# A change to a kernel

A Trainium2 kernel in raw Bass. Each change is traced through the code before it is run; then its result is given, and at the end why.

## The inputs

From the reference program:

~~~python
kernel_name = 'mk_prb_d1_jaxref_r4_67fb46'
~~~

The reference program's inputs, by name, type and shape:

~~~text
L0_attn_x: float32 [16, 512, 256]
L0_attn_Wq: float32 [256, 256]
L0_attn_bq: float32 [256]
L0_attn_Wk: float32 [256, 256]
L0_attn_bk: float32 [256]
L0_attn_Wv: float32 [256, 256]
L0_attn_bv: float32 [256]
L0_attn_Wo: float32 [256, 256]
L0_attn_bo: float32 [256]
L0_ffn_gate_weight: float32 [16, 256]
L0_ffn_expert_up: float32 [16, 256, 128]
L0_ffn_expert_down: float32 [16, 128, 256]
L0_ffn_shared_up: float32 [256, 512]
L0_ffn_shared_down: float32 [512, 256]
~~~

## The kernel

This version passes the check below. Parts that the changes do not touch are left out, as marked.

~~~python
from contextlib import ExitStack
import concourse.bass as bass
from concourse import mybir
F32 = mybir.dt.float32
F32R = mybir.dt.float32r
U32 = mybir.dt.uint32
ALU = mybir.AluOpType
ACT = mybir.ActivationFunctionType
AX_X = mybir.AxisListType.X
P = 128
N_GROUP = 4
ROUTED_SCALING = 2.5
# ... lines 13 to 32 left out
):
    B, S, D = x.shape
    E, _, I = expert_up.shape
    T = B * S
    KD = D // P
    SUB = S // P
# ... lines 39 to 48 left out
    PAIR = 2 * SUB
    assert KD == 2 and SUB == 4 and GE == 4 and SH == 4 and B % 4 == 0 and I == P and B == E
# ... lines 51 to 66 left out
    with ExitStack() as ctx:
        def sb(name, shape, dt=F32):
            return ctx.enter_context(nc.sbuf_tensor(name, shape, dt))
        def sem(name):
            return ctx.enter_context(nc.semaphore(name))
        bank = [ctx.enter_context(nc.psum_tensor(f"bank{i}", [P, 512], F32)) for i in range(8)]
# ... lines 73 to 76 left out
        earlier = sb("earlier", [P, P], F32R)
        ones_wide = sb("ones_wide", [P, P], F32R)
# ... lines 79 to 91 left out
        bq_col = sb("bq_col", [P, KD])
        bq1_col = sb("bq1_col", [P, KD])
# ... lines 94 to 106 left out
        we_raw = sb("we_raw", [P, 2, UPW + D])
        x_in = sb("x_in", [P, 2, SUB, D])
        stats = sb("stats", [P, SUB, 6])
# ... lines 110 to 115 stand in the diff
        xt_h = sb("xt_h", [P, KD, S], F32R)
        xt_l = sb("xt_l", [P, KD, S], F32R)
        k_t1 = sb("k_t1", [P, SUB, ROW])
# ... lines 119 to 121 left out
        q_f = sb("q_f", [P, KD, S])
        q_t1 = sb("q_t1", [P, KD, S])
        q_h = sb("q_h", [P, KD, S], F32R)
# ... lines 125 to 128 left out
        PW = D + 2
        p_f = sb("p_f", [P, KD, PW])
        p_h = sb("p_h", [P, KD, PW], F32R)
        p_l = sb("p_l", [P, KD, PW], F32R)
        rz = sb("rz", [P, SUB])
        attn_out = sb("attn_out", [P, 2, SUB, D])
        GP = PAIR * N_GROUP
        r_exp = sb("r_exp", [P, PAIR, E])
        r_den = sb("r_den", [P, PAIR, E])
        score = sb("score", [P, PAIR, E])
        g_hi = sb("g_hi", [P, GP, 2])
        g_lo = sb("g_lo", [P, GP, 2])
        g_top = sb("g_top", [P, GP])
        g_mid = sb("g_mid", [P, GP])
        g_low = sb("g_low", [P, GP])
        g_second = sb("g_second", [P, GP])
# ... lines 145 to 148 left out
        g_in_r = sb("g_in_r", [P, PAIR, N_GROUP], F32R)
        run = [sb(f"run{i}", [P, 4 + PAIR, N_GROUP]) for i in range(3)]
        run_all = sb("run_all", [P, 1 + PAIR, N_GROUP], F32R)
# ... lines 152 to 158 left out
        slot = sb("slot", [P, PAIR, N_GROUP])
# ... lines 160 to 178 left out
        def reused(t, shape, at=0, partitions=P):
# ... lines 180 to 187 left out
        w_raw = reused(attn_out, (4, KD, D))
        woT = reused(q_t1, (KD, D))
        gate_raw = reused(q_t1, (1, D), KD * D, E)[:, 0]
        bv_wide = reused(q_t1, (KD, P), (KD + 1) * D)
        earlier_f = reused(k_f, (1, P))[:, 0]
        ones_wide_f = reused(k_f, (1, P), P)[:, 0]
        bo_all = reused(q_f, (1, D))[:, 0]
        ebo_f = reused(q_f, (1, D), D, 1)[:, 0]
# ... lines 196 to 200 left out
        shift = reused(q_t1, (N_GROUP - 1, 2, NT))
        over = reused(k_f, (N_GROUP, NT))
        jumped = reused(q_f, (1, TILES), 0, 1)[:, 0]
        group_f = reused(q_f, (1, TILES), TILES, 1)[:, 0]
# ... lines 205 to 207 left out
        f_acc = reused(x_in, (8, D))[:, 0:2]
        f_out = reused(x_in, (8, D))[:, 2:4]
        f_x = reused(x_in, (8, D))[:, 4:6]
        f_y = reused(x_in, (8, D))[:, 6:8]
        f_got = reused(attn_out, (2, 4, D))
# ... lines 213 to 215 left out
        hidw = reused(q_f, (2, GE, I))
        ht_h = reused(q_h, (2, GE, P))
        ht_l = reused(q_l, (2, GE, P))
        def sems(*names):
            return [sem(n) for n in names]
# ... lines 221 to 225 left out
        consts_made, const_step, waits_met, consts_cast, bias_ready = sems(
            "consts_made", "const_step", "waits_met", "consts_cast", "bias_ready")
        turned, turned_hi, turned_lo, wo_copied = sems("turned", "turned_hi", "turned_lo", "wo_copied")
        folded, folded_hi, folded_lo, bvo_ready, ebo_step = sems(
# ... lines 230 to 237 stand in the diff
        q_done, q_exp, q_ready, q_hi, q_lo = sems("q_done", "q_exp", "q_ready", "q_hi", "q_lo")
        m_done, m_hi, m_lo, ksum_done, ksum_ready = sems("m_done", "m_hi", "m_lo", "ksum_done", "ksum_ready")
        p_done, p_ready, p_hi, p_lo = sems("p_done", "p_ready", "p_hi", "p_lo")
        c_done, rz_ready, attn_ready = sems("c_done", "rz_ready", "attn_ready")
        route_exp, front_step, front_ready, rank_done, rank_read, back_step, route_ready = sems(
            "route_exp", "front_step", "front_ready", "rank_done", "rank_read", "back_step", "route_ready")
        normed_stored = [sem(f"normed_stored{i}") for i in range(4)]
        attn_stored = [sem(f"attn_stored{i}") for i in range(2)]
        scattered = [sem(f"scattered{i}") for i in range(4)]
        counted, plan_step, pad_ready, padded, fourth_turned, plan_ready, rows_known = sems(
# ... lines 248 to 252 left out
        fx_done, fx_hi, fx_ready = sems("fx_done", "fx_hi", "fx_ready")
        up_done, silu_ready, weighted = sems("up_done", "silu_ready", "weighted")
        ht_done, ht_hi, ht_ready, down_done = sems("ht_done", "ht_hi", "ht_ready", "down_done")
        y_ready = sem("y_ready")
        y_stored = [sem(f"y_stored{i}") for i in range(2)]
        sums_made, sum_ready, f_ready = sems("sums_made", "sum_ready", "f_ready")
        out_stored = [sem(f"out_stored{i}") for i in range(2)]
        def wait(eng, s, value):
            if isinstance(value, int) and value <= 0:
                return
            eng.wait_ge(s, value)
        def bare(eng):
            eng.sem_inc(waits_met, 1)
        def later(at, d):
            k, r = at
            return k + (r + d) // 4, (r + d) % 4
        def idx(at):
            return 4 * at[0] + at[1]
        def half(at):
            return 2 * at[0] + at[1] // 2
# ... lines 273 to 277 left out
        def split3(dst, pairs, start=True, stop=True):
            n = 3 * len(pairs)
            k = 0
            for ah, al, bh, bl in pairs:
                for a, b in ((ah, bh), (ah, bl), (al, bh)):
                    last = nc.tensor.matmul(dst, a, b, start=start and k == 0, stop=stop and k == n - 1)
                    k += 1
            return last
# ... lines 286 to 298 left out
        assert TILES % 4 == 0 and NT % 4 == 0
# ... lines 300 to 339 left out
        FRONT_STEPS = 19
# ... lines 341 to 345 left out
        def _(sp):
            def load_x(at):
                c = idx(at)
                wait(sp, xn_ready, c - 1)
                sp.dma_start(x_in[:, at[1] % 2], batch_of(x_rows, c)).then_inc(x_loaded[at[1] % 2], 16)
# ... lines 351 to 383 left out
            def round_(at, before, now, more_x):
# ... lines 385 to 388 left out
                if before:
                    b = later(at, -1)
                    wait(sp, attn_ready, SUB * (idx(b) + 1))
                    sp.dma_start(batch_of(partial_b, idx(b)), attn_out[:, b[1] % 2]
                                 ).then_inc(attn_stored[b[1] % 2], 16)
                    if at[1] % 2 == 0:
                        for d in (-2, -1):
                            b = later(at, d)
                            wait(sp, route_ready, half(at))
                            sp.dma_start(batch_of(normed_b, idx(b)), xn[:, b[1]]).then_inc(normed_stored[b[1]], 16)
# ... lines 399 to 413 left out
            for r in range(4):
                sp.wait_ge(normed_stored[r], 16 * (B // 4))
# ... lines 416 to 425 left out
            def sparse_path():
                for r in range(4):
                    sp.wait_ge(scattered[r], 2 * SUB * 16 * (B // 4))
# ... lines 429 to 483 left out
        def _(pool):
            G = nc.gpsimd
            for t in (ident, earlier_f, ones_wide_f):
                G.memset(t[:, :], 1.0).then_inc(const_step, 1)
            G.memset(lower[:, :, :], 1.0).then_inc(const_step, 1)
            pool.wait_ge(const_step, 4)
            G.affine_select(out=ident[:, :], in_=ident[:, :], compare_op=ALU.is_equal, fill=0.0, base=0,
                            pattern=[[-1, P]], channel_multiplier=1).then_inc(consts_made, 1)
            G.affine_select(out=earlier_f[:, :], in_=earlier_f[:, :], compare_op=ALU.is_gt, fill=0.0, base=0,
                            pattern=[[1, P]], channel_multiplier=-1).then_inc(consts_made, 1)
            G.affine_select(out=lower[:, :, :], in_=lower[:, :, :], compare_op=ALU.is_gt, fill=0.0, base=0,
                            pattern=[[1, N_GROUP], [-1, N_GROUP]], channel_multiplier=0).then_inc(consts_made, 1)
            for t, step, chan in ((expert_iota, 1, 0), (region_i, REGION, 0), (pad_i, REGION, 1), (step128_i, P, 0),
                                  (tile_i, 1, 0)):
                G.iota(t[:, :], pattern=[[step, t.shape[1]]], base=0, channel_multiplier=chan
                       ).then_inc(consts_made, 1)
            G.memset(minus_half[:, :], -0.5).then_inc(consts_made, 1)
            G.memset(ones_r[:, :].bitcast(F32), 1.0).then_inc(consts_made, 1)
            G.memset(zero_rows[:, :], 0.0).then_inc(consts_made, 1)
            def expert_rest(slot, par, value):
                pool.wait_ge(expert_hi, value)
                hi = we_h[:, bass.ds(slot, 1), :].rearrange("p o w -> p (o w)")
                lo = we_l[:, bass.ds(slot, 1), :].rearrange("p o w -> p (o w)")
                G.tensor_tensor(lo, we_raw[:, par], hi.bitcast(F32), ALU.subtract).then_inc(expert_lo, 1)
            def moments(at):
                c = idx(at)
                pool.wait_ge(moments_ready, c + 1)
# ... lines 511 to 518 stand in the diff
                bare(pool)
                for s in subs:
                    for first_or_second in range(2):
                        t = (at[1] % 2) * SUB + s
                        G.indirect_dma_start(
                            out=by_group[:, :], in_=xn[:, at[1], s, :], in_offset=None,
                            out_offset=bass.IndirectOffsetOnAxis(ap=slots_now[:, first_or_second, t:t + 1], axis=0)
                        ).then_inc(scattered[at[1]], 16)
            def body(at, before, now, after):
                c = idx(at)
                if after:
                    moments(later(at, 1))
                if not now and not before:
                    for j in range(SH):
                        expert_rest(E + j, j % 2, j + 1)
                if now:
                    pool.wait_ge(xr_hi, c + 1)
                    G.tensor_tensor(xr_l[:, :, :], xn[:, at[1], :, 0:D], xr_h[:, :, :].bitcast(F32),
                                    ALU.subtract).then_inc(xr_ready, 1)
                two_back = not (isinstance(at[0], int) and c < 2)
                if two_back:
                    scatter(later(at, -2), (0, 1))
                if now:
                    pool.wait_ge(q_hi, c + 1)
                    G.tensor_tensor(q_l[:, :, :], q_f[:, :, :], q_h[:, :, :].bitcast(F32), ALU.subtract
                                    ).then_inc(q_lo, 1)
                if two_back:
                    scatter(later(at, -2), (2, 3))
                if now:
# ... lines 548 to 551 left out
            for r in range(4):
                pool.wait_ge(scattered[r], 2 * SUB * 16 * (B // 4))
            for g in range(N_GROUP):
                G.indirect_dma_start(out=by_group[:, :], in_=zero_rows[:, :], in_offset=None,
                                     out_offset=bass.IndirectOffsetOnAxis(ap=pad_at[:, g:g + 1], axis=0)
                                     ).then_inc(padded, 16)
            def sparse_path():
# ... lines 559 to 562 left out
                def gather(v, par):
                    wait(pool, sums_made, v - 1)
                    bare(pool)
                    G.tensor_copy(slots_tile[:, par, :], rows_all[:, :, bass.ds(v, 1)].rearrange("p f o -> p (f o)")
# ... lines 567 to 569 left out
                    for f in range(2):
                        G.indirect_dma_start(
# ... lines 572 to 581 left out
        def _(act):
            A = nc.scalar
            for i, (dst, w) in enumerate(((wkg_h[:, :, 0:D], 0), (wqT_h[:, :, :], 1))):
                act.wait_ge(turned, w + 1)
                A.copy(dst, bank[w][:, :].rearrange("p (c d) -> p c d", c=KD)).then_inc(turned_hi, 1)
            act.wait_ge(turned, 3)
            A.copy(wkg_h[:, :, D:ROW], bank[3][:, 0:KD * E].rearrange("p (c e) -> p c e", c=KD)
                   ).then_inc(turned_hi, 1)
            act.wait_ge(turned, 4)
            A.copy(woT[:, :, :], bank[2][:, :].rearrange("p (c d) -> p c d", c=KD)).then_inc(wo_copied, 1)
            act.wait_ge(folded, 1)
            A.copy(wvo_h[:, :, :], bank[0][:, :].rearrange("p (c d) -> p c d", c=KD)).then_inc(folded_hi, 1)
            def expert_high(slot, par, loaded, value):
# ... lines 595 to 600 stand in the diff
                    act.wait_ge(xn_ready, c + 1)
                    wait(act, m_done, c)
                    wait(act, xr_ready, c)
                    A.copy(xr_h[:, :, :], xn[:, at[1], :, 0:D]).then_inc(xr_hi, 1)
                    act.wait_ge(k_t1_ready, SUB * (c + 1))
                    wait(act, k_lo, c)
                    A.activation(k_f[:, :, :], k_t1[:, :, 0:D], ACT.Exp, bias=minus_one[:, 0:1]).then_inc(k_exp, 1)
                if before:
# ... lines 609 to 644 stand in the diff
                    A.copy(m_h[:, :, :], bank[6][:, :].rearrange("p (c d) -> p c d", c=KD)).then_inc(m_hi, 1)
                if not now and not before:
                    for j in range(SH):
                        expert_high(E + j, j % 2, shared_loaded[j % 2], 48 * (j // 2 + 1))
            attention_rounds(act, body)
            def turn_rows(n, par):
                act.wait_ge(fx_done, n + 1)
                A.copy(fx_h[:, par], bank[4 + par][:, 0:D].rearrange("p (c t) -> p c t", c=KD)).then_inc(fx_hi, 1)
            def silu(u, par):
                act.wait_ge(up_done, u + 1)
                wait(act, ht_done, u - 1)
                A.activation(hid[:, par], bank[par][:, :].rearrange("p (e i) -> p e i", e=GE), ACT.Silu
                             ).then_inc(silu_ready, 1)
            def hidden_hi(u, par):
                act.wait_ge(ht_done, u + 1)
                wait(act, down_done, u - 1)
                A.copy(ht_h[:, par], bank[2 + par][:, :].rearrange("p (e t) -> p e t", e=GE)).then_inc(ht_hi, 1)
            def sparse_path():
                def step(s):
# ... lines 664 to 672 left out
                    if s.kind(-2) == "routed":
                        act.wait_ge(down_done, s.u - 1)
                        wait(act, y_stored[s.par], 16 * s.twos(-2))
                        A.copy(f_y[:, s.par], bank[6 + s.par][:, 0:D]).then_inc(y_ready, 1)
                sparse_steps(act, step)
            def dense_path():
                turn_rows(0, 0)
                def unit(k, r, first, last):
                    u = 2 * NG * k + r
                    silu(u, r % 2)
                    if r % NG == 2 and not (last and r // NG == 1):
# ... lines 684 to 692 left out
        def _(dve):
            V = nc.vector
            V.memset(minus_one[:, :], -1.0).then_inc(bias_ready, 1)
            V.memset(p_f[:, :, D + 1:PW], 0.0).then_inc(bias_ready, 1)
# ... lines 697 to 699 left out
            V.memset(run_all[:, :, :].bitcast(F32), 0.0).then_inc(bias_ready, 1)
# ... lines 701 to 703 left out
            V.tensor_scalar(bq1_col[:, :], bq_col[:, :], 1.0, None, ALU.add).then_inc(bias_ready, 1)
            for c in range(KD):
                V.tensor_copy(bv_wide[:, c, :], bv_col[:, c:c + 1].to_broadcast([P, P])).then_inc(bias_ready, 1)
            V.tensor_scalar(ebo_f[:, :], bo_all[0:1, :], Z_EPS, None, ALU.mult).then_inc(ebo_step, 1)
# ... lines 708 to 710 left out
            V.tensor_tensor(ebo_l[:, :], ebo_f[:, :], ebo_h[:, :].bitcast(F32), ALU.subtract).then_inc(ebo_step, 1)
            for i, (dst, hi, src) in enumerate((
# ... lines 713 to 717 left out
                V.tensor_tensor(dst, src, hi.bitcast(F32), ALU.subtract).then_inc(turned_lo, 1)
            dve.wait_ge(folded_hi, 1)
            V.tensor_tensor(wvo_l[:, :, :], bank[0][:, :].rearrange("p (c d) -> p c d", c=KD),
# ... lines 721 to 762 stand in the diff
                after()
                V.tensor_tensor(g_top[:, :], g_hi[:, :, 0], g_hi[:, :, 1], ALU.max)
                V.tensor_tensor(g_mid[:, :], g_hi[:, :, 0], g_hi[:, :, 1], ALU.min)
                step(V.tensor_tensor(g_low[:, :], g_lo[:, :, 0], g_lo[:, :, 1], ALU.max))
                after()
                step(V.tensor_tensor(g_second[:, :], g_mid[:, :], g_low[:, :], ALU.max))
# ... lines 769 to 775 stand in the diff
                V.tensor_tensor(g_gt[:, :, :, :], other, mine, ALU.is_gt)
                step(V.tensor_tensor(g_ge[:, :, :, :], other, mine, ALU.is_ge))
                after()
                step(V.tensor_tensor(g_tie[:, :, :, :], g_ge[:, :, :, :],
                                     lower[:, :, :].unsqueeze(1).to_broadcast(wide), ALU.mult))
                after()
# ... lines 782 to 789 stand in the diff
                                       in1=run_all[:, PAIR, :].bitcast(F32), op0=ALU.is_lt, op1=ALU.add)
                V.tensor_copy(run_all[:, 0, :], run_all[:, PAIR, :].bitcast(F32))
                step(V.tensor_scalar(g_in_r[:, :, :], g_rank[:, :, :], 2.0, None, ALU.is_lt))
                after()
                V.tensor_tensor(run[1][:, 4:, :], run[0][:, 4:, :], run[0][:, 3:3 + PAIR, :], ALU.add)
# ... lines 795 to 801 stand in the diff
                for s in range(PAIR):
                    last = V.max(top8[:, s], masked[:, s])
# ... lines 804 to 810 stand in the diff
                step(last)
                after()
                V.tensor_tensor(fourth[:, :], fourth[:, :], top8[:, :, 3], ALU.min)
# ... lines 814 to 829 stand in the diff
                step, after, n = steps_of(back_step, BACK_STEPS * pair)
                dve.wait_ge(rank_read, pair + 1)
                dve.wait_ge(front_step, FRONT_STEPS * (pair + 1))
                V.tensor_scalar(w_sum_eps[:, :], w_sum[:, :], SUM_EPS, None, ALU.add)
                V.tensor_tensor(slot_in[:, :, :], slot[:, :, :], g_in[:, :, :], ALU.mult)
                step(V.scalar_tensor_tensor(out=slot_out[:, :, :], in0=g_in[:, :, :], scalar=-FAR, in1=slot[:, :, :],
                                            op0=ALU.mult, op1=ALU.add))
                after()
                V.reciprocal(w_rsum[:, :], w_sum_eps[:, :])
                V.tensor_reduce(slot_last[:, :], slot_in[:, :, :], AX_X, ALU.max)
                step(V.tensor_reduce(slot_first[:, :], slot_out[:, :, :], AX_X, ALU.min))
                after()
                for r in range(2):
                    b = later(at, r - 2)
                    wait(dve, scattered[b[1]], 2 * SUB * 16 * (b[0] + 1))
                V.scalar_tensor_tensor(
                    out=xn[:, at[1]:at[1] + 2, :, D:ROW].rearrange("p b s e -> p (b s) e"), in0=w_raw4[:, :, :],
                    scalar=ROUTED_SCALING, in1=w_rsum[:, :].unsqueeze(2).to_broadcast([P, PAIR, E]),
                    op0=ALU.mult, op1=ALU.mult)
                V.tensor_scalar(slots_now[:, 0, :], slot_first[:, :], FAR, None, ALU.add)
                V.tensor_copy(slots_now[:, 1, :], slot_last[:, :]).then_inc(route_ready, 1)
                dve.wait_ge(route_ready, pair + 1)
                V.tensor_copy(slots_all[:, :, bass.ds(PAIR * pair, PAIR)], slots_now[:, :, :])
                assert n[0] == BACK_STEPS, n[0]
# ... lines 854 to 864 stand in the diff
                    V.tensor_copy(region[:, :], region_i[:, :])
                    V.tensor_copy(pad_first[:, :], pad_i[:, :])
# ... lines 867 to 880 stand in the diff
                        dve.wait_ge(bvo_ready, 1)
                    wait(dve, ksum_ready, c)
                    wait(dve, p_hi, c - 1)
                    for h in range(KD):
                        last = V.scalar_tensor_tensor(out=p_f[:, h, 0:D], in0=bvo_all[:, :], scalar=ksum[:, h:h + 1],
                                                      in1=bank[7][:, h * D:(h + 1) * D], op0=ALU.mult, op1=ALU.add)
                    last.then_inc(p_ready, 1)
                if now:
                    dve.wait_ge(k_exp, c + 1)
                    V.scalar_tensor_tensor(out=k_f[:, :, :], in0=k_f[:, :, :], scalar=1.0, in1=k_t1[:, :, 0:D],
                                           op0=ALU.min, op1=ALU.max).then_inc(k_ready, 1)
                if before:
# ... lines 893 to 920 stand in the diff
                        V.tensor_tensor(xt_l[:, h], bank[4 + h][:, :], xt_h[:, h].bitcast(F32), ALU.subtract
# ... lines 922 to 928 stand in the diff
                    dve.wait_ge(ksum_done, c + 1)
                    sums = bank[1][:, 508:512].rearrange("p (h two) -> p h two", two=2)[:, :, 0]
                    V.tensor_copy(ksum[:, :], sums)
                    V.tensor_scalar(p_f[:, :, D], sums, Z_EPS, None, ALU.add).then_inc(ksum_ready, 1)
            attention_rounds(dve, body)
            step, after, _ = steps_of(plan_step, 0)
# ... lines 935 to 946 left out
            V.tensor_scalar(jump[:, :], n_tiles[:, :], -float(P), float(REGION), ALU.mult, ALU.add)
# ... lines 948 to 955 left out
            step(V.tensor_tensor(jumps[:, :, :], past[:, :, :],
                                 jump[0:1, :].unsqueeze(2).to_broadcast([1, N_GROUP, TILES]), ALU.mult))
# ... lines 958 to 961 left out
            V.scalar_tensor_tensor(out=tile_row[:, :], in0=tile_no[:, :], scalar=float(P), in1=jumped[:, :],
                                   op0=ALU.mult, op1=ALU.add)
            V.tensor_scalar(tile_expert[:, :], group_f[:, :], float(GE), None, ALU.mult)
# ... lines 965 to 969 left out
            def turn_rows(n, par):
                dve.wait_ge(fx_hi, n + 1)
                V.tensor_tensor(fx_l[:, par], bank[4 + par][:, 0:D].rearrange("p (c t) -> p c t", c=KD),
                                fx_h[:, par].bitcast(F32), ALU.subtract).then_inc(fx_ready, 1)
            def weigh(par, rows_par, first):
                V.tensor_tensor(hidw[:, par], hid[:, par],
                                f_rows[:, rows_par, bass.ds(first, GE)].unsqueeze(2).to_broadcast([P, GE, I]),
                                ALU.mult).then_inc(weighted, 1)
            def hidden_lo(u, par):
                dve.wait_ge(ht_hi, u + 1)
                V.tensor_tensor(ht_l[:, par], bank[2 + par][:, :].rearrange("p (e t) -> p e t", e=GE),
                                ht_h[:, par].bitcast(F32), ALU.subtract).then_inc(ht_ready, 1)
            def sparse_path():
# ... lines 983 to 1020 left out
                for g in range(N_GROUP - 1):
                    step_(V.tensor_tensor(slots_all[:, :, :], slots_all[:, :, :], shift[:, g], ALU.subtract))
# ... lines 1023 to 1025 left out
            def dense_path():
# ... lines 1027 to 1035 left out
                def unit(k, r, first, last):
# ... lines 1037 to 1041 left out
                    if g == 2 and not (last and par == 1):
# ... lines 1043 to 1053 left out
        def _(pe):
            T_ = nc.tensor
            pe.wait_ge(consts_made, 1)
            def turn_weight(w, b):
                pe.wait_ge(setup_loads[w], 16)
                for r in range(KD):
                    for c in range(KD):
                        last = T_.transpose(bank[b][:, c * D + r * P:c * D + (r + 1) * P],
                                            w_raw[:, w, r, c * P:(c + 1) * P], ident[:, :])
                last.then_inc(turned, 1)
# ... lines 1064 to 1066 left out
            for c in range(KD):
                last = T_.transpose(bank[3][:, c * E:(c + 1) * E], gate_raw[:, c * P:(c + 1) * P], ident[0:E, 0:E])
            last.then_inc(turned, 1)
# ... lines 1070 to 1073 left out
            for h in range(KD):
                for m in range(KD):
                    last = T_.matmul(bank[0][:, h * D:(h + 1) * D], w_raw[:, 3, m, h * P:(h + 1) * P], woT[:, m, :],
                                     start=(m == 0), stop=(m == KD - 1))
            last.then_inc(folded, 1)
            pe.wait_ge(bias_ready, 12)
            for m in range(KD):
                last = T_.matmul(bank[1][:, 0:D], bv_wide[:, m, :], woT[:, m, :], start=(m == 0), stop=(m == KD - 1))
            last.then_inc(folded, 1)
            pe.wait_ge(folded_lo, 1)
            pe.wait_ge(bvo_ready, 1)
            pe.wait_ge(turned_lo, 3)
            pe.wait_ge(ebo_step, 3)
# ... lines 1087 to 1108 stand in the diff
                        split3(bank[s % 2][:, 0:ROW],
                               [(xt_h[:, h, cols], xt_l[:, h, cols], wkg_h[:, h, :], wkg_l[:, h, :])
                                for h in range(KD)]).then_inc(k_done, 1)
# ... lines 1112 to 1117 stand in the diff
                        one = ones_wide[0:1, :]
                        T_.matmul(dst, one, ebo_h[:, :], start=True, stop=False)
                        T_.matmul(dst, one, ebo_l[:, :], start=False, stop=False)
                        last = split3(dst, [(m_h[:, d, cols], m_l[:, d, cols], wvo_h[:, d, :], wvo_l[:, d, :])
                                            for d in range(KD)], start=False)
                    last.then_inc(p_done, 1)
                if now:
                    for h in range(KD):
                        wait(pe, q_exp, KD * (c - 1) + h + 1)
                        cols = slice(h * P, (h + 1) * P)
# ... lines 1128 to 1147 stand in the diff
                    n = later(at, 1)
                    pe.wait_ge(xn_ready, c + 2)
                    wait(pe, xt_ready, KD * (c + 1))
                    for s in range(SUB):
                        for h in range(KD):
                            last = T_.transpose(bank[4 + h][:, s * P:(s + 1) * P], xn[:, n[1], s, h * P:(h + 1) * P],
                                                ident[:, :])
                    last.then_inc(xt_done, 1)
                if now:
                    pe.wait_ge(xr_ready, c + 1)
                    pe.wait_ge(k_lo, c + 1)
                    wait(pe, m_lo, c)
                    for h in range(KD):
                        cols = slice(h * P, (h + 1) * P)
                        last = split3(bank[6][:, h * D:(h + 1) * D],
# ... lines 1163 to 1170 stand in the diff
                            for s in range(SUB):
                                last = T_.matmul(bank[1][:, 508 + 2 * h:510 + 2 * h], kk[:, s, cols], ones_r[:, :],
                                                 start=(n == 0 and s == 0), stop=(n == 1 and s == SUB - 1))
                    last.then_inc(ksum_done, 1)
            attention_rounds(pe, body)
            pe.wait_ge(attn_ready, SUB * B)
            T_.matmul(bank[1][:, 0:N_GROUP], ones_wide[:, :], run_all[:, PAIR, :], start=True, stop=True
                      ).then_inc(counted, 1)
            pe.wait_ge(fourth_turned, 1)
            T_.transpose(bank[0][:, 0:P], bv_wide[:, 0, :], ident[:, :]).then_inc(fourth_turned, 1)
            pe.wait_ge(expert_lo, NE)
            def turn_rows(buf, par, count_):
                pe.wait_ge(rows_loaded[buf], count_)
                for h in range(KD):
                    last = T_.transpose(bank[4 + par][:, h * P:(h + 1) * P], f_rows[:, buf, h * P:(h + 1) * P],
                                        ident[:, :])
                last.then_inc(fx_done, 1)
            def up(u, par, rows_par, first):
                wait(pe, silu_ready, u - 1)
                mov = [[w[:, bass.ds(first, GE), h * I:(h + 1) * I] for w in (we_h, we_l)] for h in range(KD)]
                split3(bank[par][:, :].rearrange("p (e i) -> p e i", e=GE),
                       [(fx_h[:, rows_par, h], fx_l[:, rows_par, h], mov[h][0], mov[h][1])
                        for h in range(KD)]).then_inc(up_done, 1)
            def turn_hidden(u, par, src):
                wait(pe, ht_ready, u - 1)
                for e in range(GE):
                    last = T_.transpose(bank[2 + par][:, e * P:(e + 1) * P], src[:, par, e, :], ident[:, :])
                last.then_inc(ht_done, 1)
            def down(u, par, y_par, first, start, stop):
# ... lines 1200 to 1202 left out
                split3(bank[6 + y_par][:, 0:D],
# ... lines 1204 to 1290 left out
~~~

## The check

Each version is built for the chip and then run in the instruction-level simulator with its race detector on. The run must end, and the outputs must be finite and agree with the reference within bounds. A version can fail by a data race, a semaphore race, a deadlock, NaN or inf, wrong values, a read of memory that it has not written, or a refusal by the build. The simulator fills memory that was never written with NaN and refuses most reads of bytes that still belong to an earlier tile.

## Change 1, to the kernel above

~~~diff
--- before.py
+++ after.py
@@ -110,6 +110,8 @@
         mean_var = sb("mean_var", [P, 2, SUB, 2])
         var_eps = sb("var_eps", [P, SUB])
         rstd = sb("rstd", [P, 2, SUB])
+        mean_neg = sb("mean_neg", [P, SUB])
+        shift_neg = sb("shift_neg", [P, 2, SUB])
         xn = sb("xn", [P, 4, SUB, ROW])
         xr_h = sb("xr_h", [P, SUB, D], F32R)
         xr_l = sb("xr_l", [P, SUB, D], F32R)
@@ -230,8 +232,8 @@
             "folded", "folded_hi", "folded_lo", "bvo_ready", "ebo_step")
         expert_hi, expert_lo = sems("expert_hi", "expert_lo")
         x_loaded = [sem(f"x_loaded{i}") for i in range(2)]
-        stats_done, moments_ready, var_ready, rstd_ready, xn_ready = sems(
-            "stats_done", "moments_ready", "var_ready", "rstd_ready", "xn_ready")
+        stats_done, moments_ready, var_ready, var_done, rstd_ready, xn_ready = sems(
+            "stats_done", "moments_ready", "var_ready", "var_done", "rstd_ready", "xn_ready")
         xr_hi, xr_ready, xt_done, xt_hi, xt_ready = sems("xr_hi", "xr_ready", "xt_done", "xt_hi", "xt_ready")
         k_done, k_t1_ready, k_exp, k_ready, k_hi, k_lo = sems(
             "k_done", "k_t1_ready", "k_exp", "k_ready", "k_hi", "k_lo")
@@ -511,8 +513,14 @@
                 bare(pool)
                 G.tensor_scalar(var_eps[:, :], mean_var[:, at[1] % 2, :, 1], LN_EPS, None, ALU.add
                                 ).then_inc(var_ready, 1)
-                pool.wait_ge(var_ready, c + 1)
+                G.tensor_scalar(mean_neg[:, :], mean_var[:, at[1] % 2, :, 0], -1.0, None, ALU.mult
+                                ).then_inc(var_ready, 1)
+                wait(pool, xn_ready, c - 1)
+                pool.wait_ge(var_ready, 2 * (c + 1))
                 G.tensor_tensor(rstd[:, at[1] % 2], var_eps[:, :], minus_half[:, :], ALU.pow
+                                ).then_inc(var_done, 1)
+                pool.wait_ge(var_done, c + 1)
+                G.tensor_tensor(shift_neg[:, at[1] % 2], mean_neg[:, :], rstd[:, at[1] % 2], ALU.mult
                                 ).then_inc(rstd_ready, 1)
             def scatter(at, subs):
                 pool.wait_ge(route_ready, half(at) + 1)
@@ -595,6 +603,16 @@
                 act.wait_ge(loaded, value)
                 A.copy(we_h[:, bass.ds(slot, 1), :].rearrange("p o w -> p (o w)"), we_raw[:, par]
                        ).then_inc(expert_hi, 1)
+            def normalise(at):
+                c, par = idx(at), at[1] % 2
+                act.wait_ge(rstd_ready, c + 1)
+                wait(act, normed_stored[at[1]], 16 * at[0])
+                wait(act, scattered[at[1]], 2 * SUB * 16 * at[0])
+                wait(act, xr_ready, c - 3)
+                for s in range(SUB):
+                    last = A.activation(xn[:, at[1], s, 0:D], x_in[:, par, s], ACT.Identity,
+                                        bias=shift_neg[:, par, s:s + 1], scale=rstd[:, par, s:s + 1])
+                last.then_inc(xn_ready, 1)
             def body(at, before, now, after):
                 c, par = idx(at), at[1] % 2
                 if now:
@@ -609,36 +627,40 @@
                     act.wait_ge(p_ready, c)
                     wait(act, c_done, SUB * (c - 1))
                     A.copy(p_h[:, :, :], p_f[:, :, :]).then_inc(p_hi, 1)
+                def q_exponential(h):
+                    act.wait_ge(q_done, KD * c + h + 1)
+                    wait(act, q_lo, c)
+                    A.activation(q_f[:, h, :], bank[2 + h][:, :], ACT.Exp, bias=bq_col[:, h:h + 1])
+                    A.activation(q_t1[:, h, :], bank[2 + h][:, :], ACT.Identity, bias=bq1_col[:, h:h + 1]
+                                 ).then_inc(q_exp, 1)
                 if now:
+                    q_exponential(0)
                     act.wait_ge(k_ready, c + 1)
                     wait(act, ksum_done, c)
                     A.copy(k_h[:, :, :], k_f[:, :, :]).then_inc(k_hi, 1)
-                    for h in range(KD):
-                        act.wait_ge(q_done, KD * c + h + 1)
-                        wait(act, q_lo, c)
-                        A.activation(q_f[:, h, :], bank[2 + h][:, :], ACT.Exp, bias=bq_col[:, h:h + 1])
-                        A.activation(q_t1[:, h, :], bank[2 + h][:, :], ACT.Identity, bias=bq1_col[:, h:h + 1]
-                                     ).then_inc(q_exp, 1)
-                    wait(act, front_ready, half(at))
+                    q_exponential(1)
+                    if par == 0:
+                        wait(act, front_step, FRONT_STEPS * (half(at) - 1) + 1)
                     A.activation(r_exp[:, par * SUB:(par + 1) * SUB, :], k_t1[:, :, D:ROW], ACT.Exp, scale=-1.0
                                  ).then_inc(route_exp, 1)
+                if after:
+                    normalise(later(at, 1))
                 if before:
                     b = later(at, -1)
                     wait(act, attn_stored[b[1] % 2], 16 * half(b))
                     for s in range(SUB):
                         act.wait_ge(rz_ready, SUB * (c - 1) + s + 1)
-                        A.activation(attn_out[:, b[1] % 2, s], bank[s % 2][:, 0:D], ACT.Copy, scale=rz[:, s:s + 1]
+                        A.activation(attn_out[:, b[1] % 2, s], bank[s][:, 0:D], ACT.Copy, scale=rz[:, s:s + 1]
                                      ).then_inc(attn_ready, 1)
-                if now:
-                    act.wait_ge(q_ready, KD * (c + 1))
-                    wait(act, c_done, SUB * c)
-                    A.copy(q_h[:, :, :], q_f[:, :, :]).then_inc(q_hi, 1)
                 if after:
                     act.wait_ge(xt_done, c + 2)
                     wait(act, q_done, KD * (c + 1))
                     for h in range(KD):
                         A.copy(xt_h[:, h, :], bank[4 + h][:, :]).then_inc(xt_hi, 1)
                 if now:
+                    act.wait_ge(q_ready, KD * (c + 1))
+                    wait(act, c_done, SUB * c)
+                    A.copy(q_h[:, :, :], q_f[:, :, :]).then_inc(q_hi, 1)
                     expert_high(c, par, expert_loaded[par], 48 * (half(at) + 1))
                     act.wait_ge(m_done, c + 1)
                     wait(act, p_done, c)
@@ -721,42 +743,43 @@
                             wvo_h[:, :, :].bitcast(F32), ALU.subtract).then_inc(folded_lo, 1)
             dve.wait_ge(folded, 2)
             V.tensor_tensor(bvo_all[:, :], bank[1][:, 0:D], bo_all[:, :], ALU.add).then_inc(bvo_ready, 1)
+            def row_statistics(at, s):
+                c, par = idx(at), at[1] % 2
+                dve.wait_ge(x_loaded[par], 16 * (half(at) + 1))
+                V.bn_stats(stats[:, s], x_in[:, par, s]).then_inc(stats_done, 1)
             def statistics(at):
                 c, par = idx(at), at[1] % 2
-                dve.wait_ge(x_loaded[par], 16 * (half(at) + 1))
-                for s in range(SUB):
-                    last = V.bn_stats(stats[:, s], x_in[:, par, s])
-                last.then_inc(stats_done, 1)
-                dve.wait_ge(stats_done, c + 1)
+                dve.wait_ge(stats_done, SUB * (c + 1))
+                wait(dve, rstd_ready, c - 1)
                 bare(dve)
                 for s in range(SUB):
                     last = V.bn_aggr(mean_var[:, par, s], stats[:, s])
                 last.then_inc(moments_ready, 1)
-            def normalise(at):
-                c, par = idx(at), at[1] % 2
-                dve.wait_ge(rstd_ready, c + 1)
-                wait(dve, normed_stored[at[1]], 16 * at[0])
-                wait(dve, scattered[at[1]], 2 * SUB * 16 * at[0])
-                wait(dve, xr_ready, c - 3)
-                for s in range(SUB):
-                    last = V.tensor_scalar(xn[:, at[1], s, 0:D], x_in[:, par, s], mean_var[:, par, s, 0:1],
-                                           rstd[:, par, s:s + 1], ALU.subtract, ALU.mult)
-                last.then_inc(xn_ready, 1)
-            def steps_of(semaphore, base):
-                n = [0]
+            def steps_of(semaphore, base, start=0):
+                n = [start]
                 def step(ins):
                     n[0] += 1
                     ins.then_inc(semaphore, 1)
                 def after():
                     dve.wait_ge(semaphore, base + n[0])
                 return step, after, n
-            def route_front(pair, wait_rank):
-                step, after, n = steps_of(front_step, FRONT_STEPS * pair)
+            ROUTE_STEPS = (2, 4, 4, 2, 2, 2, 3)
+            assert sum(ROUTE_STEPS) == FRONT_STEPS
+            def route_part(pair, part):
+                start = sum(ROUTE_STEPS[:part])
+                step, after, n = steps_of(front_step, FRONT_STEPS * pair, start)
+                if part > 0:
+                    after()
+                return step, after, n
+            def route_scores(pair):
+                step, after, n = route_part(pair, 0)
                 dve.wait_ge(route_exp, 2 * pair + 2)
                 step(V.tensor_scalar(r_den[:, :, :], r_exp[:, :, :], 1.0, None, ALU.add))
                 after()
                 step(V.reciprocal(score[:, :, :], r_den[:, :, :]))
-                after()
+                assert n[0] == sum(ROUTE_STEPS[:1]), n[0]
+            def route_group_scores(pair):
+                step, after, n = route_part(pair, 1)
                 g4 = score[:, :, :].rearrange("p s (g e) -> p (s g) e", g=N_GROUP)
                 V.tensor_tensor(g_hi[:, :, :], g4[:, :, 0:2], g4[:, :, 2:4], ALU.max)
                 step(V.tensor_tensor(g_lo[:, :, :], g4[:, :, 0:2], g4[:, :, 2:4], ALU.min))
@@ -769,7 +792,9 @@
                 after()
                 step(V.tensor_tensor(g_score[:, :, :].rearrange("p s g -> p (s g)"), g_top[:, :], g_second[:, :],
                                      ALU.add))
-                after()
+                assert n[0] == sum(ROUTE_STEPS[:2]), n[0]
+            def route_group_ranks(pair):
+                step, after, n = route_part(pair, 2)
                 wide = [P, PAIR, N_GROUP, N_GROUP]
                 mine = g_score[:, :, :].unsqueeze(3).to_broadcast(wide)
                 other = g_score[:, :, :].unsqueeze(2).to_broadcast(wide)
@@ -782,8 +807,11 @@
                 step(V.tensor_tensor(g_beats[:, :, :, :], g_gt[:, :, :, :], g_tie[:, :, :, :], ALU.max))
                 after()
                 step(V.tensor_reduce(g_rank[:, :, :], g_beats[:, :, :, :], AX_X, ALU.add))
-                after()
-                wait_rank()
+                assert n[0] == sum(ROUTE_STEPS[:3]), n[0]
+            def route_groups(pair):
+                step, after, n = route_part(pair, 3)
+                g4 = score[:, :, :].rearrange("p s (g e) -> p (s g) e", g=N_GROUP)
+                wait(dve, rank_done, pair)
                 V.tensor_scalar(g_in[:, :, :], g_rank[:, :, :], 2.0, None, ALU.is_lt)
                 V.tensor_scalar(run[0][:, 5:, :], g_rank[:, 1:, :], 2.0, None, ALU.is_lt)
                 V.scalar_tensor_tensor(out=run[0][:, 4, :], in0=g_rank[:, 0, :], scalar=2.0,
@@ -795,7 +823,9 @@
                 step(V.tensor_tensor(masked[:, :, :].rearrange("p s (g e) -> p (s g) e", g=N_GROUP), g4,
                                      g_in[:, :, :].rearrange("p s g -> p (s g)").unsqueeze(2).to_broadcast(
                                          [P, PAIR * N_GROUP, GE]), ALU.mult))
-                after()
+                assert n[0] == sum(ROUTE_STEPS[:4]), n[0]
+            def route_top(pair):
+                step, after, n = route_part(pair, 4)
                 step(V.tensor_tensor(run[2][:, 4:, :], run[1][:, 4:, :], run[1][:, 2:2 + PAIR, :], ALU.add))
                 after()
                 bare(dve)
@@ -804,7 +834,9 @@
                 step(last)
                 V.tensor_tensor(run_all[:, 1:, :], run[2][:, 4:, :], run[2][:, 0:PAIR, :], ALU.add
                                 ).then_inc(front_ready, 1)
-                after()
+                assert n[0] == sum(ROUTE_STEPS[:5]), n[0]
+            def route_experts(pair):
+                step, after, n = route_part(pair, 5)
                 bare(dve)
                 for s in range(PAIR):
                     last = V.max_index(top8_at[:, s], top8[:, s], masked[:, s])
@@ -814,16 +846,18 @@
                 step(V.tensor_tensor(hit[:, :, :, :],
                                      expert_iota[:, :].unsqueeze(1).unsqueeze(3).to_broadcast([P, PAIR, E, 4]),
                                      top8_at[:, :, 0:4].unsqueeze(2).to_broadcast([P, PAIR, E, 4]), ALU.is_equal))
-                after()
+                assert n[0] == sum(ROUTE_STEPS[:6]), n[0]
+            def route_weights(pair):
+                step, after, n = route_part(pair, 6)
                 step(V.tensor_reduce(chosen[:, :, :], hit[:, :, :, :], AX_X, ALU.add))
                 after()
                 step(V.tensor_tensor(w_raw4[:, :, :], chosen[:, :, :], score[:, :, :], ALU.mult))
                 after()
                 step(V.tensor_reduce(w_sum[:, :], w_raw4[:, :, :], AX_X, ALU.add))
-                assert n[0] == FRONT_STEPS, n[0]
+                assert n[0] == sum(ROUTE_STEPS[:7]), n[0]
             def read_slots(pair):
                 dve.wait_ge(rank_done, pair + 1)
-                V.tensor_tensor(slot[:, :, :], bank[1][:, 0:GP].rearrange("p (s g) -> p s g", g=N_GROUP),
+                V.tensor_tensor(slot[:, :, :], bank[7][:, 0:GP].rearrange("p (s g) -> p s g", g=N_GROUP),
                                 region[:, :].unsqueeze(1).to_broadcast([P, PAIR, N_GROUP]), ALU.add
                                 ).then_inc(rank_read, 1)
             def route_back(at, pair):
@@ -854,11 +888,11 @@
             def body(at, before, now, after):
                 c = idx(at)
                 even = at[1] % 2 == 0
-                if before and even:
-                    read_slots(half(at) - 1)
+                pair = half(at)
                 if after and not now:
+                    for s in range(SUB):
+                        row_statistics(later(at, 1), s)
                     statistics(later(at, 1))
-                    normalise(later(at, 1))
                     dve.wait_ge(consts_made, CONSTS)
                     V.tensor_copy(earlier[:, :], earlier_f[:, :])
                     V.tensor_copy(ones_wide[:, :], ones_wide_f[:, :])
@@ -867,14 +901,18 @@
                     V.tensor_copy(step128[:, :], step128_i[:, :])
                     V.tensor_copy(tile_no[:, :], tile_i[:, :]).then_inc(consts_cast, 1)
                     dve.wait_ge(consts_cast, 1)
-                if now:
-                    for s in range(SUB):
+                for s in range(SUB):
+                    if now:
                         dve.wait_ge(k_done, SUB * c + s + 1)
                         wait(dve, route_exp, c)
                         V.tensor_tensor(k_t1[:, s], bank[s % 2][:, 0:ROW], bk1_all[:, :], ALU.add
                                         ).then_inc(k_t1_ready, 1)
-                    if after:
-                        statistics(later(at, 1))
+                        if after:
+                            row_statistics(later(at, 1), s)
+                    if before and even:
+                        (route_groups, route_top, route_experts, route_weights)[s](pair - 1)
+                if now and after:
+                    statistics(later(at, 1))
                 if before:
                     dve.wait_ge(p_done, c)
                     if not now:
@@ -893,28 +931,28 @@
                     dve.wait_ge(p_hi, c)
                     V.tensor_tensor(p_l[:, :, :], p_f[:, :, :], p_h[:, :, :].bitcast(F32), ALU.subtract
                                     ).then_inc(p_lo, 1)
-                if now and after:
-                    normalise(later(at, 1))
                 if before and even:
-                    route_back(later(at, -2), half(at) - 1)
+                    read_slots(pair - 1)
+                def q_elu(h):
+                    dve.wait_ge(q_exp, KD * c + h + 1)
+                    V.scalar_tensor_tensor(out=q_f[:, h], in0=q_f[:, h], scalar=1.0, in1=q_t1[:, h],
+                                           op0=ALU.min, op1=ALU.max).then_inc(q_ready, 1)
                 if now:
-                    for h in range(KD):
-                        dve.wait_ge(q_exp, KD * c + h + 1)
-                        V.scalar_tensor_tensor(out=q_f[:, h], in0=q_f[:, h], scalar=1.0, in1=q_t1[:, h],
-                                               op0=ALU.min, op1=ALU.max).then_inc(q_ready, 1)
-                def reciprocals(subs):
-                    for s in subs:
-                        dve.wait_ge(c_done, SUB * (c - 1) + s + 1)
-                        wait(dve, attn_ready, SUB * (c - 2) + s + 1)
-                        V.reciprocal(rz[:, s:s + 1], bank[s % 2][:, D:D + 1]).then_inc(rz_ready, 1)
-                if before:
-                    reciprocals((0, 1))
+                    q_elu(0)
+                if before and even:
+                    route_back(later(at, -2), pair - 1)
                 if now:
                     dve.wait_ge(k_hi, c + 1)
                     V.tensor_tensor(k_l[:, :, :], k_f[:, :, :], k_h[:, :, :].bitcast(F32), ALU.subtract
                                     ).then_inc(k_lo, 1)
+                    q_elu(1)
                 if before:
-                    reciprocals((2, 3))
+                    for s in range(SUB):
+                        dve.wait_ge(c_done, SUB * (c - 1) + s + 1)
+                        wait(dve, attn_ready, SUB * (c - 2) + s + 1)
+                        V.reciprocal(rz[:, s:s + 1], bank[s][:, D:D + 1]).then_inc(rz_ready, 1)
+                if now and not even:
+                    route_scores(pair)
                 if after:
                     for h in range(KD):
                         dve.wait_ge(xt_hi, KD * (c + 1) + h + 1)
@@ -922,7 +960,8 @@
                                         ).then_inc(xt_ready, 1)
                 if now:
                     if not even:
-                        route_front(half(at), lambda: wait(dve, rank_done, half(at)))
+                        route_group_scores(pair)
+                        route_group_ranks(pair)
                     dve.wait_ge(m_hi, c + 1)
                     V.tensor_tensor(m_l[:, :, :], bank[6][:, :].rearrange("p (c d) -> p c d", c=KD),
                                     m_h[:, :, :].bitcast(F32), ALU.subtract).then_inc(m_lo, 1)
@@ -1087,22 +1126,12 @@
             def body(at, before_, now, after):
                 c = idx(at)
                 even = at[1] % 2 == 0
-                if before_ and even:
-                    pe.wait_ge(front_ready, half(at))
-                    pe.wait_ge(ksum_ready, c)
-                    pe.wait_ge(consts_cast, 1)
-                    T_.matmul(bank[1][:, 0:GP], earlier[:, :], g_in_r[:, :, :].rearrange("p s g -> p (s g)"),
-                              start=True, stop=False)
-                    T_.matmul(bank[1][:, 0:GP], ones_wide[:, :],
-                              run_all[:, 0:PAIR, :].rearrange("p s g -> p (s g)"), start=False, stop=True
-                              ).then_inc(rank_done, 1)
                 if now:
                     pe.wait_ge(xt_ready, KD * (c + 1))
                     for s in range(SUB):
                         if s < 2:
+                            wait(pe, attn_ready, SUB * (c - 1))
                             wait(pe, ksum_ready, c)
-                            if s == 1 and before_ and even:
-                                pe.wait_ge(rank_read, half(at))
                         else:
                             pe.wait_ge(k_t1_ready, SUB * c + s - 1)
                         cols = slice(s * P, (s + 1) * P)
@@ -1112,6 +1141,7 @@
                 if before_:
                     pe.wait_ge(m_lo, c)
                     wait(pe, p_ready, c - 1)
+                    wait(pe, rank_read, half(at) - 1 if even else half(at))
                     for h in range(KD):
                         cols = slice(h * P, (h + 1) * P)
                         dst = bank[7][:, h * D:(h + 1) * D]
@@ -1128,20 +1158,25 @@
                         split3(bank[2 + h][:, :],
                                [(wqT_h[:, d, cols], wqT_l[:, d, cols], xt_h[:, d, :], xt_l[:, d, :])
                                 for d in range(KD)]).then_inc(q_done, 1)
+                if before_ and even:
+                    pe.wait_ge(front_ready, half(at))
+                    pe.wait_ge(p_ready, c)
+                    pe.wait_ge(consts_cast, 1)
+                    T_.matmul(bank[7][:, 0:GP], earlier[:, :], g_in_r[:, :, :].rearrange("p s g -> p (s g)"),
+                              start=True, stop=False)
+                    T_.matmul(bank[7][:, 0:GP], ones_wide[:, :],
+                              run_all[:, 0:PAIR, :].rearrange("p s g -> p (s g)"), start=False, stop=True
+                              ).then_inc(rank_done, 1)
                 if before_:
                     pe.wait_ge(p_lo, c)
                     pe.wait_ge(q_lo, c)
                     for s in range(SUB):
-                        if s < 2:
-                            if now:
-                                pe.wait_ge(k_t1_ready, SUB * c + s + 3)
-                            else:
-                                pe.wait_ge(ksum_ready, c)
-                                pe.wait_ge(rank_read, half(at))
-                        else:
-                            pe.wait_ge(attn_ready, SUB * (c - 1) + s - 1)
+                        if s == 0:
+                            pe.wait_ge(k_t1_ready, SUB * (c + 1) if now else SUB * c)
+                        elif s == 2:
+                            pe.wait_ge(q_exp, KD * (c + 1) if now else KD * c)
                         cols = slice(s * P, (s + 1) * P)
-                        split3(bank[s % 2][:, 0:PW],
+                        split3(bank[s][:, 0:PW],
                                [(q_h[:, d, cols], q_l[:, d, cols], p_h[:, d, :], p_l[:, d, :])
                                 for d in range(KD)]).then_inc(c_done, 1)
                 if after:
@@ -1163,8 +1198,6 @@
                                       [(xr_h[:, s, cols], xr_l[:, s, cols], k_h[:, s, :], k_l[:, s, :])
                                        for s in range(SUB)])
                     last.then_inc(m_done, 1)
-                    pe.wait_ge(k_t1_ready, SUB * (c + 1))
-                    wait(pe, attn_ready, SUB * c)
                     for h in range(KD):
                         cols = slice(h * P, (h + 1) * P)
                         for n, kk in enumerate((k_h, k_l)):
~~~

### Trace

1. Hunks in order.
- SBUF: `mean_neg` [P,4] and `shift_neg` [P,2,4] are new.
- Semaphores: `var_done` is new.
- Pool `moments`: makes `mean_neg`, `rstd`, `shift_neg`; `var_ready` now rises by 2 a batch; `rstd_ready` moves to the last op.
- ACT: new `normalise` writes `xn`. `body` is reordered, and `attn_out` reads `bank[s]` instead of `bank[s % 2]`.
- DVE: `row_statistics` and `statistics`; `route_front` becomes seven parts; `read_slots` reads bank 7; `rz` reads `bank[s]`.
- PE: the rank matmul moves to bank 7 after the q matmuls. Context goes to banks 0–3. Two waits leave the ksum block, and `attn_ready` is waited on before k instead.

2. Are the new small tensors written before they are read, and not overwritten early? For batch c, `mean_neg` and `var_eps` bring `var_ready` to 2(c+1), and Pool waits for that. `rstd` brings `var_done` to c+1, waited on before `shift_neg` reads it. `normalise` waits for `rstd_ready` c+1, which follows both. `rstd[:, c%2]` was last read by `normalise(c-2)`, and `wait(pool, xn_ready, c - 1)` covers that. `mean_var[:, c%2]` is rewritten after `wait(dve, rstd_ready, c - 1)`. `mean_neg` for c+1 waits on `moments_ready`; those moments come after k_done(c), which depends on xn_ready c+1 and so on `shift_neg(c)`. All ordered.

3. Is the formula right? `Identity` gives x·rstd + (−mean·rstd), with [P,1] operands for bias and scale, which ScalarE accepts. The result equals (x−mean)·rstd up to rounding.

4. `xn` reuse: slot c%4 held batch c−4. ACT waits for `normed_stored` 16·k, `scattered` 128·k and `xr_ready` c−3. DVE no longer waits for `normed_stored`. Its write of columns D:ROW in `route_back` follows xn_ready of the same slots through PE transpose, `xt_hi` and `xt_l`, so the order survives.

5. Step counts: the parts give 2, 4, 4, 2, 2, 2, 3, which sum to 19 = FRONT_STEPS. Each later part begins with `after()`. For pair 1 at part 3 the wait is 19 + 10, already issued in the previous odd round. `r_exp` is overwritten after `FRONT_STEPS * (half(at) - 1) + 1`, the completed `r_den`, its only printed reader. Agrees.

6. Could the new order deadlock? Round c=2: DVE runs k_t1 s=0..3 with the four route parts between. `route_top` gives `front_ready` 1. PE does k, p, q, then waits for `front_ready` 1 and `p_ready` 2. DVE gives p_ready after p_done 2, which PE issued earlier. ACT reaches p_h, so p_lo follows; then `read_slots` waits for `rank_done`, which PE gives before context. ACT's `normalise(3)` needs Pool moments(3), whose statistics come right after the k_t1 loop. PE transposes wait for xn_ready 4, which ACT gives before `attn_out`; ACT's `xt_h` comes after `attn_out`, whose context matmuls PE has already issued. No cycle appears in the middle round. In round 0 there is no `before`, so PE runs k, q, transposes, m and ksum. In the final round `after` is false, or only `before` runs: PE waits for `k_t1_ready` SUB·c, already reached.

7. Bank 7: p is written after `p_ready` c−1 and `rank_read`. For c=2 that is half−1 = 0; for c=3 it is 1, the rank of round 2. The rank matmul waits for `p_ready` c, so DVE has read p. Ordered.

8. Banks 2 and 3: context s=2 waits for `q_exp` KD(c+1), so both q reads are finished. The next q follows the k wait `wait(pe, attn_ready, SUB * (c - 1))`, which in round c+1 is SUB·c, all four attn reads. Safe. The epilogue dropped `ksum_ready`, but `p_lo` c follows DVE's own `ksum_ready` wait, so the sums read has finished.

9. Bank 1 has a third user: the ksum matmul into `bank[1][:, 508 + 2 * h:510 + 2 * h]`. Removed just before it are `pe.wait_ge(k_t1_ready, SUB * (c + 1))` and `wait(pe, attn_ready, SUB * c)`. Is the first still covered? Yes: `k_lo` c+1 comes from DVE after all four k_t1 ops.

10. Is the second still covered? Take c=1. Context s=1 of batch 0 lands in bank 1, columns 0:258. DVE then reads `bank[1][:, D:D + 1]`, and ACT reads `bank[s][:, 0:D]` with s=1 and brings `attn_ready` to 2. PE goes on to the transposes (xn_ready 3, xt_ready 4), then m (xr_ready 2, k_lo 2, m_lo 1), then ksum.
- xn_ready 3 comes from `normalise(2)`, which ACT issues before `attn_out`.
- xr_ready 2 follows xr_h at the top of ACT's round.
- k_lo 2 is issued by DVE before the `rz` loop.
- m_lo 1 and xt_ready 4 belong to the previous round.
None of them follows the `rz` read or the `attn_out` read of bank 1. The only remaining `attn_ready` wait is before k of the next round, after ksum.

11. Does it matter with disjoint columns, 508:512 against 0:257? The Trainium skill's PSUM page says a TensorE write and a ScalarE or VectorE read of one bank and quadrant collide even at disjoint columns, and tells authors to guard by bank. All 128 partitions are used on both sides, so every quadrant is shared. Thus in every round with `before` and `now`, PE's ksum write to bank 1 is unordered with DVE's read for `rz` and with ACT's read for `attn_out`. The m matmuls in between make overlap less likely in time, but they are no ordering.

12. Remaining places: context s=0 waits for all of k_t1, so banks 0 and 1 are free of k reads. The new SBUF is 48 bytes per partition.

13. The arithmetic, step counts and wait cycles close. One fault stands: ksum's bank 1 write lost its order against the attention reads of the same bank. The forecast is a data race by PSUM bank conflict, first met in round 1. The doubt is that the bytes are disjoint, so only a check at bank level reports it.

Verdict before the run: it fails with a data race (chance of passing: 32 in 100).

### Result

The version failed with a data race.

~~~text
PsumBankConflict: PSUM bank conflict (core 0): PE WRITE(bank1) and the earlier Activation READ(bank1) both use PSUM bank 1, partitions 0-31, and nothing orders them: the earlier instruction is Activation instruction #47 and engine PE is only synchronized with Activation instructions through #45.
Prior Instruction I-1579 : ACT Activation wait:S[rz_ready]>=2 out=[dt.float32@attn_out_set+256:[[2048, 128], [1, 256]]] in=[dt.float32@bank1_set:[[512, 128], [1, 256]], 0, dt.float32@rz_set+1:[[4, 128], [1, 1]], 0] func=ActivationFunctionType.Copy  update:S[attn_ready]++1
Current Instruction I-4891 :  PE Matmult out=[dt.float32@bank1_set+508:[[512, 128], [1, 2]]] in=[dt.float32r@ones_r_set:[[2, 128], [1, 2]], dt.float32r@k_h_set:[[1024, 128], [1, 128]]] start_tensor_calc=True stop_tensor_calc=False tile_size=(128, 128) tile_position=(0, 0) 
~~~

## Trying a fix

Steps 9 to 11 found it. Matmult I-4891 is the ksum write at `bank1_set+508`; I-1579, waiting on `rz_ready` 2, is the `attn_out` read of context s=1. PE reaches Activation #45 but not #47, whose completion the removed `attn_ready` wait covered.

~~~diff
--- before.py
+++ after.py
@@ -1199,4 +1199,5 @@
                                        for s in range(SUB)])
                     last.then_inc(m_done, 1)
+                    wait(pe, attn_ready, SUB * c)
                     for h in range(KD):
                         cols = slice(h * P, (h + 1) * P)
~~~

In round c ACT brings `attn_ready` to SUB * c, and each of its reads follows the DVE reciprocal through `rz_ready`, so both bank 1 readers precede ksum. No cycle should arise: PE has already issued the context matmuls and transposes, and neither the `rz` loop nor `attn_out` needs this round's ksum. The remaining risk is another conflict, hidden so far, among the moved banks or in left-out lines. Chance of passing: 79 in 100.

The patched version passed the check.

The run confirms that the restored wait clears the bank 1 conflict and that no conflict hidden behind it stops the check; the patched version was not run on a chip. The patch cures the fault but orders more than needed: 4 * (c - 1) + 2 would do, so ksum also waits for the reads of banks 2 and 3. It takes back one deleted line and makes the `attn_ready` wait before k redundant.

## Why change 1 failed

The deciding rule is the Trainium skill's PSUM page: different engines may not use one bank and quadrant at once, even at disjoint columns. On a chip an overlap raises `PSUM_COLLISION` and the read mostly returns wrong data. Whether these two overlap in time was not run.

Before the change, the deleted wait held ksum until all four attention reads of the batch before were done, and through `rz_ready` the DVE reads ahead of them.

The trace in hindsight. Steps 9 to 11 decided it: the deleted wait, the c = 1 walk, and the bank rule at disjoint columns.

Step 10 is false in "The only remaining `attn_ready` wait is before k of the next round": `pe.wait_ge(attn_ready, SUB * B)` also stands after the rounds. That wait comes later still, so the finding holds.

The result settles step 13's doubt: the checker reports a conflict by bank although the bytes are disjoint. The DVE `rz` read that step 11 also named is not in the message; the patched version orders it through ACT.

To carry over. When a change moves matmul outputs to other PSUM banks or deletes waits, list every user of each bank, small side columns included, and check that an order remains between any two engines' accesses to the same bank and quadrant.
